# A change to a kernel

A Trainium2 kernel in Tile for eight cores. Each change is traced through the code before it is run; then its result is given, and at the end why.

## The inputs

From the reference program:

~~~python
kernel_name = 'mk_adaln_d1_jaxref_r4_1bcd97'
~~~

The reference program's inputs, by name, type and shape, before any split over the cores:

~~~text
L0_attn_x: bfloat16 [4, 1024, 256]
L0_attn_Wq_w: bfloat16 [256, 256]
L0_attn_Wq_b: bfloat16 [256]
L0_attn_Wk_w: bfloat16 [256, 256]
L0_attn_Wk_b: bfloat16 [256]
L0_attn_Wv_w: bfloat16 [256, 256]
L0_attn_Wv_b: bfloat16 [256]
L0_attn_Wo_w: bfloat16 [256, 256]
L0_attn_Wo_b: bfloat16 [256]
L0_ffn_cond: bfloat16 [4, 1024, 128]
L0_ffn_mask: bfloat16 [4, 1024]
L0_ffn_W_shared: bfloat16 [256, 256]
L0_ffn_W_expert: bfloat16 [256, 256]
L0_ffn_W_gate: bfloat16 [256, 7]
L0_ffn_bias: bfloat16 [256]
L0_c: bfloat16 [4, 256]
L0_wmod: bfloat16 [256, 1536]
~~~

## The kernel

This version passes the check below.

~~~python
from concourse import bass, mybir
from contextlib import ExitStack
BF = mybir.dt.bfloat16
F32 = mybir.dt.float32
U32 = mybir.dt.uint32
ALU = mybir.AluOpType
ACT = mybir.ActivationFunctionType
AX = mybir.AxisListType
ET = mybir.EngineType
def input_shard_spec():
    return {
        "L0_attn_x": (("core_a", "core_b"), None, None),
        "L0_c": (("core_a", "core_b"), None),
    }
def kernel(tc, ins, outs):
    nc = tc.nc
    x = ins["L0_attn_x"]
    out = outs[0]
    D, T, NT, H, S = 256, 1024, 4, 16, 16
    mm = nc.tensor.matmul
    hp = nc.gpsimd.partition_id() % 2
    h = nc.sync.partition_id() % 2
    with ExitStack() as ctx:
        cst = ctx.enter_context(tc.sbuf_pool(name="cst", bufs=1))
        wk = ctx.enter_context(tc.sbuf_pool(name="wk", bufs=2))
        pP = ctx.enter_context(tc.sbuf_pool(name="pP", bufs=6))
        xs = cst.tile([128, 8, D], BF, name="xs")
        rows = cst.tile([10, 128], BF, name="rows")
        w_nat = {n: cst.tile([128, 2, D], BF, name="n" + n) for n in ("q", "k", "v", "o", "s", "e")}
        wmod = cst.tile([128, 2, 6 * D], BF, name="wmod")
        xo = cst.tile([128, NT, D], BF, name="xo")
        W = {"q": ins["L0_attn_Wq_w"], "k": ins["L0_attn_Wk_w"], "v": ins["L0_attn_Wv_w"],
             "o": ins["L0_attn_Wo_w"], "s": ins["L0_ffn_W_shared"], "e": ins["L0_ffn_W_expert"]}
        xv = x[:].rearrange("o (j p) d -> p (o j) d", p=128)
        wmv = ins["L0_wmod"][:].rearrange("(c p) e -> p c e", p=128)
        bias_src = [ins["L0_c"][:].rearrange("o (r f) -> (o r) f", r=2)] + [
            ins[n][:].rearrange("(r f) -> r f", r=2)
            for n in ("L0_attn_Wq_b", "L0_attn_Wv_b", "L0_attn_Wo_b", "L0_ffn_bias")]
        CC, BQ, BV, BO, FB = 0, 2, 4, 6, 8
        def ldw(eng, n):
            eng.dma_start(out=w_nat[n][:], in_=W[n][:].rearrange("(c p) d -> p c d", p=128))
        def ldr(eng, k):
            eng.dma_start(out=rows[2 * k:2 * k + 2, :], in_=bias_src[k])
        ldr(nc.scalar, 0)
        nc.sync.dma_start(out=xs[:, 0:2, :], in_=xv[:, 0:2, :])
        nc.sync.dma_start(out=xs[:, 2:4, :], in_=xv[:, 2:4, :])
        ldw(nc.sync, "q")
        nc.sync.dma_start(out=wmod[:, :, 0:512], in_=wmv[:, :, 0:512])
        nc.scalar.preload_act_table_set("natural_log_exp_and_others")
        ldw(nc.sync, "k")
        ldr(nc.sync, 1)
        ldw(nc.sync, "v")
        nc.sync.dma_start(out=xs[:, 4:8, :], in_=xv[:, 4:8, :])
        for k in range(2, 5):
            ldr(nc.sync, k)
        nc.sync.dma_start(out=wmod[:, :, 512:1536], in_=wmv[:, :, 512:1536])
        ldw(nc.sync, "o")
        ldw(nc.sync, "s")
        ldw(nc.sync, "e")
        xov = x[:].rearrange("o (t p h) d -> p (o t) h d", p=128, h=2)
        nc.sync.dma_start(out=xo[:].rearrange("p t (h d) -> p t h d", h=1), in_=xov[:, :, bass.ds(h, 1), :])
        zero = cst.tile([128, 512], BF, name="zero")
        nc.vector.memset(zero[:].bitcast(U32), 0)
        ident = cst.tile([128, 128], BF, name="ident")
        nc.vector.memset(ident[:], 0.0)
        eoe = cst.tile([128, 3, 64], BF, name="eoe")
        nc.vector.memset(eoe[:], 0.0)
        hm8 = cst.tile([128, 8], BF, name="hm8")
        nc.vector.memset(hm8[:], 1.0)
        mhalf = cst.tile([128, 2], F32, name="mhalf")
        nc.vector.memset(mhalf[:], -0.5)
        lnv = cst.tile([128, 2], F32, name="lnv")
        epsc = cst.tile([128, 1], F32, name="epsc")
        nc.vector.memset(epsc[:], 1e-5)
        mfull = cst.tile([128, 65], BF, name="mfull")
        nc.vector.memset(mfull[:], 1.0)
        vaug = [cst.tile([128, 2, H, S + 1], BF, name=f"vaug{t}") for t in range(NT)]
        for t in range(NT):
            nc.vector.memset(vaug[t][:, :, :, S:S + 1], 1.0)
        ones = cst.tile([128, 128], BF, name="ones")
        nc.vector.memset(ones[:], 1.0)
        nc.gpsimd.affine_select(out=ident[:], in_=ident[:], compare_op=ALU.not_equal, fill=1.0, base=0,
                                pattern=[[-1, 128]], channel_multiplier=1)
        nc.gpsimd.affine_select(out=eoe[:, 0:2, :], in_=eoe[:, 0:2, :], compare_op=ALU.not_equal, fill=1.0,
                                base=0, pattern=[[-1, 2], [-2, 64]], channel_multiplier=1)
        nc.gpsimd.affine_select(out=hm8[:], in_=hm8[:], compare_op=ALU.is_ge, fill=0.0, base=0,
                                pattern=[[-16, 8]], channel_multiplier=1)
        nc.gpsimd.affine_select(out=hm8[:], in_=hm8[:], compare_op=ALU.is_ge, fill=0.0, base=15,
                                pattern=[[16, 8]], channel_multiplier=-1)
        swap = cst.tile([128, 128], BF, name="swap")
        pL = [cst.tile([128, H, 128], BF, name=f"pL{t}") for t in range(NT)]
        for t in range(2):
            nc.vector.memset(pL[t][:].bitcast(U32)[:, :, 32:64], 0)
        perm = cst.tile([128, 128], BF, name="perm")
        mask = cst.tile([128, 64], BF, name="mask")
        hm = cst.tile([128, 8, 128], BF, name="hm")
        hT = [[cst.tile([128, 256], BF, name=f"hT{t}{k}") for k in range(2)] for t in range(NT)]
        kT = [cst.tile([128, 2, 256], BF, name=f"kT{t}") for t in range(NT)]
        qP = [[cst.tile([128, 8, 128], BF, name=f"qP{t}{e}") for e in range(2)] for t in range(NT)]
        wT = {n: cst.tile([128, 2, D], BF, name="t" + n) for n in ("q", "k", "v", "o", "f", "f0")}
        modA = cst.tile([128, 4], F32, name="modA")
        mod = cst.tile([128, 8], F32, name="mod")
        SA, CA, GA, SB, CB, GB = 0, 2, 0, 2, 4, 6
        flat = "p a b -> p (a b)"
        def bn(src, st, mv, i):
            nc.vector.bn_stats(out=st[:, i, :], in_=src)
            nc.vector.bn_aggr(out=mv[:, i, :], in_=st[:, i, :])
        def rstd_act(dst, var, n):
            nc.scalar.activation(lnv[:, 0:n], var, ACT.Ln, bias=epsc[:])
            nc.scalar.activation(dst, lnv[:, 0:n], ACT.Exp, scale=-0.5)
        xh = [cst.tile([128, 2, D], BF, name=f"xh{t}") for t in range(NT)]
        rsd = [cst.tile([128, 2], F32, name=f"rsd{t}") for t in range(NT)]
        vep = [cst.tile([128, 2], F32, name=f"vep{t}") for t in range(NT)]
        nbs = cst.tile([128, NT, 2], F32, name="nbs")
        lnst = [(cst.tile([128, 2, 6], F32, name=f"st{t}"), cst.tile([128, 2, 2], F32, name=f"mv{t}")) for t in range(NT)]
        def norm_stat(t, i):
            nc.vector.bn_stats(out=lnst[t][0][:, i, :], in_=xs[:, 2 * t + 1 - i, :])
        def norm_aggr(t):
            for i in range(2):
                nc.vector.bn_aggr(out=lnst[t][1][:, i, :], in_=lnst[t][0][:, i, :])
        def norm_rs(t, act=False):
            var = lnst[t][1][:, :, 1]
            if act:
                return rstd_act(rsd[t][:], var, 2)
            nc.gpsimd.tensor_scalar(out=vep[t][:], in0=var, scalar1=1e-5, scalar2=0.0, op0=ALU.add, op1=ALU.add)
            nc.gpsimd.tensor_tensor(out=rsd[t][:], in0=vep[t][:], in1=mhalf[:], op=ALU.pow)
        def normalize(t, i, pool=False):
            mean, rs, src = lnst[t][1][:, i, 0:1], rsd[t][:, i:i + 1], xs[:, 2 * t + 1 - i, :]
            if not pool:
                nc.vector.tensor_scalar(out=xh[t][:, i, :], in0=src, scalar1=mean, scalar2=rs, op0=ALU.subtract, op1=ALU.mult)
                return
            nb = nbs[:, t, i:i + 1]
            nc.gpsimd.tensor_scalar(out=nb, in0=mean, scalar1=rs, scalar2=-1.0, op0=ALU.mult, op1=ALU.mult)
            nc.gpsimd.tensor_scalar(out=xh[t][:, i, :], in0=src, scalar1=rs, scalar2=nb, op0=ALU.mult, op1=ALU.add)
        def wtrans(p, src):
            for dc in range(2):
                for ec in range(2):
                    mm(p[:, dc * 256 + ec * 128: dc * 256 + ec * 128 + 128],
                       lhsT=src[:, ec, dc * 128:(dc + 1) * 128], rhs=ident[:], start=True, stop=True)
        def tposeT(t, kc, p):
            for i in range(2):
                mm(p[:, i * 128: i * 128 + 128], lhsT=xh[t][:, i, kc * 128:(kc + 1) * 128], rhs=perm[:], start=True, stop=True)
        def proj_k(t, ps):
            for et in range(2):
                for kc in range(2):
                    mm(ps[et][:, 0:256], lhsT=wT["k"][:, kc, et * 128:(et + 1) * 128],
                       rhs=hT[t][kc][:], start=(kc == 0), stop=(kc == 1))
        def proj_q(t, p):
            for et in range(2):
                for kc in range(2):
                    mm(p[:, et * 128:(et + 1) * 128], lhsT=wT["q"][:, kc, et * 128:(et + 1) * 128],
                       rhs=hT[t][kc][:].rearrange("p (j n) -> p j n", n=128)[:, :, 0:64], start=(kc == 0), stop=(kc == 1))
        def proj_v(t, p):
            for i in range(2):
                for kc in range(2):
                    mm(p[:, i * 256:(i + 1) * 256], lhsT=hT[t][kc][:, i * 128:(i + 1) * 128],
                       rhs=wT["v"][:, kc, :], start=(kc == 0), stop=(kc == 1))
        def evac_h(t, p, kc, act=False):
            dst, src = hT[t][kc][:], p[:, 0:256]
            if act:
                nc.scalar.activation(dst, src, ACT.Identity, scale=modA[:, CA + kc:CA + kc + 1],
                                     bias=modA[:, SA + kc:SA + kc + 1])
            else:
                nc.vector.tensor_scalar(out=dst, in0=src, scalar1=modA[:, CA + kc:CA + kc + 1],
                                        scalar2=modA[:, SA + kc:SA + kc + 1], op0=ALU.mult, op1=ALU.add)
        def evac_k(t, p, act=False):
            (nc.scalar.copy if act else nc.vector.tensor_copy)(kT[t][:].rearrange(flat), p[:])
        def evac_v(t, p, act=False):
            (nc.scalar.copy if act else nc.vector.tensor_copy)(
                vaug[t][:, :, :, 0:S], p[:].rearrange("p (j h s) -> p j h s", j=2, h=H))
        qb = [cst.tile([128, 2, 128], BF, name=f"qb{t}") for t in range(NT)]
        def evac_q(t, p):
            nc.vector.tensor_tensor(out=qb[t][:], in0=p[:, 0:256].rearrange("p (e n) -> p e n", e=2),
                                    in1=cols[:, BQ:BQ + 2].unsqueeze(2).broadcast_to([128, 2, 128]), op=ALU.add)
        def expand(t, et, lo=0, hi=8):
            nc.vector.tensor_tensor(out=qP[t][et][:, lo:hi, :], in0=qb[t][:, et, :].unsqueeze(1).broadcast_to([128, hi - lo, 128]),
                                    in1=hm[:, lo:hi, :], op=ALU.mult)
        def expand_pool(t, et):
            for hd in range(8):
                nc.gpsimd.tensor_scalar(out=qP[t][et][:, hd, :], in0=qb[t][:, et, :], scalar1=hmf[:, hd:hd + 1],
                                        scalar2=0.0, op0=ALU.mult, op1=ALU.add)
        banks = []
        for t in range(NT):
            full = [(t, "F", c, g) for c in range(2 * t) for g in range(4)]
            diag = [(t, "E", 2 * t + 1, g) for g in range(4)] + [(t, "L", 2 * t, g) for g in range(2)]
            if t < NT - 1:
                banks += full + diag
            else:
                banks += [b for b in full if b[3] < 2] + diag + [b for b in full if b[3] > 1]
        banks[:6] = [banks[k] for k in (0, 1, 4, 2, 3, 5)]
        SIZES = (1, 2, 2)
        units, i = [], 0
        while i < len(banks):
            n = min(SIZES[len(units) % 3], len(banks) - i)
            units.append(banks[i:i + n])
            i += n
        NU = len(units)
        first_of, last_of = {}, {}
        def half(b):
            return int(b[0] == NT - 1 and b[3] >= (1 if b[1] == "L" else 2))
        for b in banks:
            first_of.setdefault((b[0], half(b)), b)
            last_of[b[0], half(b)] = b
        def bank_et(b):
            return b[3] if b[1] == "L" else b[3] // 2
        def qk(u, st):
            for n, (t, kind, c, g) in enumerate(u):
                kc = slice((c % 2) * 128, (c % 2) * 128 + 128)
                if kind == "L":
                    et, rhs = g, qP[t][g][:, :, 0:64]
                else:
                    et, rhs = g // 2, qP[t][g // 2][:, 4 * (g % 2):4 * (g % 2) + 4, :]
                mm(st[:, n, :], lhsT=kT[c // 2][:, et, kc], rhs=rhs, start=True, stop=True)
        def runs(u):
            r, n = [], 0
            while n < len(u):
                m = n + 1
                while m < len(u) and (u[m][1] == "L") == (u[n][1] == "L"):
                    m += 1
                r.append((n, m))
                n = m
            return r
        def expo(u, st, pt):
            for n, m in runs(u):
                t, kind, c, g = u[n]
                if kind == "L":
                    nc.scalar.activation(pL[t][:, 8 * g:8 * g + 8 * (m - n), 0:64],
                                         st[:, n:m, :].rearrange("p n (h c) -> p (n h) c", c=64), ACT.Exp, scale=1.0 / 16.0)
                else:
                    nc.scalar.activation(pt[:, 4 * n:4 * m, :].rearrange(flat), st[:, n:m, :].rearrange(flat), ACT.Exp,
                                         scale=1.0 / 16.0)
        def masks(u, pt, eng):
            for n, (t, kind, c, g) in enumerate(u):
                if kind == "E" and (n == 0 or u[n - 1][1] != "E"):
                    m = 2 if len(u) > n + 1 and u[n + 1][1] == "E" else 1
                    v, k = pt[:, 4 * n:4 * n + 4 * m, 64:128], 4 * m
                elif kind == "L" and (n == 0 or u[n - 1][1] != "L"):
                    m = 2 if len(u) > n + 1 and u[n + 1][1] == "L" else 1
                    v, k = pL[t][:, 8 * g:8 * g + 8 * m, 0:64], 8 * m
                else:
                    continue
                eng.tensor_tensor(out=v, in0=v, in1=mask[:].unsqueeze(1).broadcast_to([128, k, 64]), op=ALU.mult)
        def pvb(b, n, pt):
            t, kind, c, g = b
            heads = range(8 * g, 8 * g + 8) if kind == "L" else range(4 * g, 4 * g + 4)
            key, o, h0 = (t, half(b)), obank, 0
            if half(b):
                o, h0 = M("O3"), 8
            for a, hd in enumerate(heads):
                lw = pL[t][:, hd, :] if kind == "L" else pt[:, 4 * n + a, :]
                mm(o[:, (hd - h0) * 17:(hd - h0 + 1) * 17], lhsT=lw, rhs=vaug[c // 2][:, c % 2, hd, :],
                   start=(b == first_of[key] and a == 0), stop=(b == last_of[key] and hd == heads[-1]), skip_group_check=True)
        rowR = cst.tile([128, 2, D], BF, name="rowR")
        rowF = cst.tile([128, 2, D], F32, name="rowF")
        fin = [cst.tile([128, D], BF, name=f"fin{t}") for t in range(NT)]
        every = [cst.tile([128, 8, D], BF, name=f"every{t}") for t in range(NT)]
        def modulate_mm(p, lo, hi):
            for m in range(lo, hi):
                for kc in range(2):
                    mm(p[:, m - lo:m - lo + 1], lhsT=wmod[:, kc, m * 128:(m + 1) * 128], rhs=sil[:, kc:kc + 1],
                       start=(kc == 0), stop=(kc == 1))
        wog = cst.tile([128, 2, D], BF, name="wog")
        wfg = cst.tile([128, 2, D], BF, name="wfg")
        wse = cst.tile([128, 2, D], F32, name="wse")
        bb = cst.tile([128, 4], F32, name="bb")
        rb = cst.tile([128, 4], BF, name="rb")
        cvs = cst.tile([128, 4], F32, name="cvs")
        dg = cst.tile([128, 4, 128], BF, name="dg")
        tl = {}
        per_t = lambda n, shape, dt: [cst.tile(shape, dt, name=f"{n}{t}") for t in range(NT)]
        ri_all = cst.tile([128, NT, H], F32, name="ri_all")
        ri = [ri_all[:, t, :] for t in range(NT)]
        SAFE = 1e25
        okc = cst.tile([128, NT, H], F32, name="okc")
        oks = cst.tile([128, 2], BF, name="oks")
        okall = cst.tile([128, 8, 2], BF, name="okall")
        flag = cst.tile([1, 2], U32, name="flag")
        fsum = cst.tile([1, 2], F32, name="fsum")
        on = per_t("on", [128, D], BF)
        oT = per_t("oT", [128, 2, 128], BF)
        st2 = per_t("lst", [128, 6], F32)
        mv2 = per_t("lmv", [128, 2], F32)
        ve2 = per_t("lve", [128, 1], F32)
        rs2 = per_t("lrs", [128, 1], F32)
        h2 = per_t("h2", [128, D], BF)
        hT2 = per_t("hTT", [128, 2, 128], BF)
        xb = per_t("xb", [128, D], F32)
        x1 = per_t("x1", [128, D], F32)
        x1b = per_t("x1b", [128, D], F32)
        cst6 = cst.tile([128, 3, 6], F32, name="cst6")
        cmv = cst.tile([128, 3, 2], F32, name="cmv")
        wTc = cst.tile([128, 2, D], BF, name="wTc")
        xc = cst.tile([128, D], BF, name="xc")
        xcT = cst.tile([128, 2, 128], BF, name="xcT")
        x1r = cst.tile([128, D], F32, name="x1r")
        sgn = cst.tile([128, 2, 2], F32, name="sgn")
        def transpose2(p, src, idm):
            for c in range(2):
                mm(p[:, c * 128:(c + 1) * 128], lhsT=src[:, c * 128:(c + 1) * 128], rhs=idm[:], start=True, stop=True)
        def proj(p, act, w):
            for c in range(2):
                mm(p[:, 0:256], lhsT=act[:, c, :], rhs=w[:, c, :], start=(c == 0), stop=(c == 1))
        def wo(t, p):
            wo_rest(t, p)
            wo_main(t, p)
        def wo_rest(t, p):
            x = p[:, 0:256]
            mm(x, lhsT=ident[:], rhs=xo[:, t, :], start=True, stop=False, skip_group_check=True)
            mm(x, lhsT=ones[:], rhs=rowR[:, 0, :], start=False, stop=False, skip_group_check=True)
        def wo_main(t, p):
            x = p[:, 0:256]
            for c in range(2):
                mm(x, lhsT=oT[t][:, c, :], rhs=wT["o"][:, c, :], start=False, stop=(c == 1), skip_group_check=True)
        def ffn(t, p):
            x = p[:, 0:256]
            mm(x, lhsT=ones[:], rhs=rowR[:, 1, :], start=False, stop=False, skip_group_check=True)
            for c in range(2):
                mm(x, lhsT=hT2[t][:, c, :], rhs=wT["f"][:, c, :], start=False, stop=(c == 1), skip_group_check=True)
        def rowcols(p):
            for k, w in ((0, "o"), (1, "f0")):
                for ec in range(2):
                    for kc in range(2):
                        mm(p[:, 2 * k + ec:2 * k + ec + 1], lhsT=wT[w][:, kc, ec * 128:(ec + 1) * 128],
                           rhs=rb[:, 2 * k + kc:2 * k + kc + 1], start=(kc == 0), stop=(kc == 1))
        def rowsum(p):
            for k in range(2):
                mm(p[:, k * 256:(k + 1) * 256], lhsT=ones[:], rhs=dg[:, 2 * k:2 * k + 2, :].rearrange(flat), start=True, stop=True)
        def send(t):
            cc.remote_dma_broadcast_einops(every[t][:], fin[t][:], remote_sem=cc.sems[t], repeat="R p f -> S p R f")
            cc.wait_inc(cc.sems[t], 16, acquire=[every[t][:]])
            store(t, every[t])
        PIECES = [(0, 16), (16, 48), (48, 80), (80, 112), (112, 128)]
        every3 = [cst.tile([b - a, 8, D], BF, name=f"every3{k}") for k, (a, b) in enumerate(PIECES)]
        def send_rows(t, k):
            a, b = PIECES[k]
            sem = cc.sems[NT + 1 + k] if k else cc.sems[t]
            cc.remote_dma_broadcast_einops(every3[k][:], fin[t][a:b, :], remote_sem=sem, repeat="R p f -> S p R f")
            cc.wait_inc(sem, 16, acquire=[every3[k][:]])
            (nc.sync, nc.scalar)[k % 2].dma_start(out=out[:].rearrange("b (t p h) e -> t p b (h e)", p=128, h=2)[t, a:b],
                                                  in_=every3[k][:].rearrange("p (b h) e -> p b (h e)", h=2))
        nmask = cst.tile([128, 2, 128], BF, name="nmask")
        mx = cst.tile([128, 2], F32, name="mx")
        pS = cst.tile([128, T], BF, name="pS")
        pST = cst.tile([128, 8, 128], BF, name="pST")
        again = [cst.tile([128, 8, D], BF, name=f"again{t}") for t in range(NT)]
        def store(t, src):
            nc.sync.dma_start(out=out[:].rearrange("b (t p h) e -> t p b (h e)", p=128, h=2)[t],
                              in_=src[:].rearrange("p (b h) e -> p b (h e)", h=2))
        def row_sums_ok():
            nc.vector.tensor_scalar(out=okc[:], in0=ri_all[:], scalar1=1.0 / SAFE, scalar2=SAFE, op0=ALU.max, op1=ALU.min)
            nc.vector.tensor_tensor(out=okc[:], in0=okc[:], in1=ri_all[:], op=ALU.is_equal)
            nc.vector.tensor_reduce(out=oks[:], in_=okc[:].rearrange("p t h -> p (t h)").unsqueeze(1).broadcast_to([128, 2, NT * H]),
                                    axis=AX.X, op=ALU.min)
            cc.remote_dma_broadcast_einops(okall[:], oks[:], remote_sem=cc.sems[NT], repeat="R p f -> S p R f")
            cc.wait_inc(cc.sems[NT], 16, acquire=[okall[:]])
        def count_flags(p):
            mm(p[0:1, 0:16], lhsT=ones[:, 0:1], rhs=okall[:].rearrange(flat), start=True, stop=True)
            nc.vector.tensor_reduce(out=fsum[:, 0:1], in_=p[0:1, 0:16], axis=AX.X, op=ALU.add)
            nc.vector.tensor_scalar(out=flag[:, 0:1], in0=fsum[:, 0:1], scalar1=2047.5, scalar2=None, op0=ALU.is_lt)
        def tail_plain(t, m0, m1):
            ov = obank[:, 0:272].rearrange("p (h s) -> p h s", s=17)
            nc.vector.reciprocal(ri[t], ov[:, :, 16])
            nc.vector.tensor_tensor(out=on[t][:].rearrange("p (h s) -> p h s", s=16), in0=ov[:, :, 0:16],
                                    in1=ri[t].unsqueeze(2).broadcast_to([128, H, 16]), op=ALU.mult)
            transpose2(m0, on[t], swap)
            nc.vector.tensor_copy(oT[t][:].rearrange(flat), m0[:, 0:256])
            wo(t, m1)
            bn(m1[:, 0:256], st2[t][:].unsqueeze(1), mv2[t][:].unsqueeze(1), 0)
            rstd_act(rs2[t][:], mv2[t][:, 1:2], 1)
            nc.vector.tensor_scalar(out=h2[t][:], in0=m1[:, 0:256], scalar1=mv2[t][:, 0:1], scalar2=rs2[t][:],
                                    op0=ALU.subtract, op1=ALU.mult)
            transpose2(m0, h2[t], ident)
            nc.vector.tensor_copy(hT2[t][:].rearrange(flat), m0[:, 0:256])
            ffn(t, m1)
            nc.vector.tensor_copy(fin[t][:], m1[:, 0:256])
        def redo():
            m0, m1 = mbank
            v = nc.vector
            BIG = 1e38
            v.memset(nmask[:], 0.0)
            v.memset(nmask[:, 0, 64:128], -BIG)
            for j in range(2):
                v.tensor_scalar(out=nmask[:, j, 64 * j:64 * j + 64], in0=mask[:], scalar1=-1.0, scalar2=BIG, op0=ALU.add, op1=ALU.mult)
            sc = sbuf[2][:].rearrange("p a b -> p (a b)")
            tr = sbuf[1][:].rearrange("p a b -> p (a b)")
            for t in range(NT):
                n = 256 * (t + 1)
                for hd in range(H):
                    et = hd // 8
                    for c in range(t + 1):
                        mm(sc[:, c * 256:(c + 1) * 256], lhsT=qP[t][et][:, hd % 8, :], rhs=kT[c][:, et, :], start=True, stop=(c < t),
                           skip_group_check=True)
                    for j in range(2):
                        mm(sc[:, n - 256 + j * 128:n - 128 + j * 128], lhsT=nmask[:, j, :], rhs=ident[:], start=False, stop=True,
                           skip_group_check=True)
                    v.tensor_reduce(out=mx[:, 0:1], in_=sc[:, 0:n], axis=AX.X, op=ALU.max)
                    v.tensor_scalar(out=mx[:, 1:2], in0=mx[:, 0:1], scalar1=-1.0 / 16.0, scalar2=None, op0=ALU.mult)
                    nc.scalar.activation(pS[:, 0:n], sc[:, 0:n], ACT.Exp, bias=mx[:, 1:2], scale=1.0 / 16.0)
                    for j in range(2 * (t + 1)):
                        mm(tr[:, j * 128:(j + 1) * 128], lhsT=pS[:, j * 128:(j + 1) * 128], rhs=ident[:], start=True, stop=True)
                    v.tensor_copy(pST[:].rearrange(flat)[:, 0:n], tr[:, 0:n])
                    for j in range(2 * (t + 1)):
                        mm(obank[:, hd * 17:(hd + 1) * 17], lhsT=pST[:, j, :], rhs=vaug[j // 2][:, j % 2, hd, :],
                           start=(hd == 0 and j == 0), stop=(hd == H - 1 and j == 2 * t + 1), skip_group_check=True)
                tail_plain(t, m0, m1)
            sem = cc.sems[NT + 1]
            for t in range(NT):
                cc.remote_dma_broadcast_einops(again[t][:], fin[t][:], remote_sem=sem, repeat="R p f -> S p R f")
            cc.wait_inc(sem, 16 * NT, acquire=[e[:] for e in again])
            for t in range(NT):
                store(t, again[t])
        with tc.collective(replica_groups=[list(range(8))], shared_outs=[e[:] for e in every] + [okall[:]] + [e[:] for e in again + every3], sems=NT + 1 + len(PIECES)) as cc, \
                tc.manual_schedule(engines={ET.PE, ET.Activation, ET.DVE, ET.Pool, ET.SP}):
            nc.gpsimd.tensor_copy(eoe[:, 2, :], eoe[:, 0, :])
            nc.gpsimd.tensor_copy(perm[:], eoe[:].rearrange("p a b -> p (a b)")[:, bass.ds(hp * 64, 128)])
            psA = tc.psum_pool(name="psA", bufs=1)
            with psA as pool0:
                A = [pool0.tile([128, 512], F32, name=f"A{k}") for k in range(8)]
                def warm(n, w=512):
                    for _ in range(n):
                        mm(A[7][:, 0:w], lhsT=zero[:, 0:128], rhs=zero[:, 0:w], start=True, stop=True)
                cols = cst.tile([128, 4], F32, name="cols")
                cols2 = cst.tile([128, 6], F32, name="cols2")
                hmf = cst.tile([128, 8], F32, name="hmf")
                sg = cst.tile([128, 2], F32, name="sg")
                sil = cst.tile([128, 2], BF, name="sil")
                pc = A[6]
                nc.scalar.copy(hm[:], hm8[:].unsqueeze(2).broadcast_to([128, 8, 128]))
                nc.gpsimd.tensor_copy(hmf[:], hm8[:])
                nc.gpsimd.affine_select(out=mfull[0:64, 0:64], in_=mfull[0:64, 0:64], compare_op=ALU.is_ge, fill=0.0,
                                        base=0, pattern=[[1, 64]], channel_multiplier=-1)
                nc.gpsimd.affine_select(out=mfull[64:128, :], in_=mfull[64:128, :], compare_op=ALU.is_ge, fill=0.0,
                                        base=-1, pattern=[[1, 65]], channel_multiplier=-1)
                nc.gpsimd.tensor_copy(mask[0:64, :], mfull[0:64, 0:64])
                nc.gpsimd.tensor_copy(mask[64:128, :], mfull[64:128, bass.ds(hp, 64)])
                nc.gpsimd.tensor_copy(swap[:, 0:64], ident[:, 64:128])
                nc.gpsimd.tensor_copy(swap[:, 64:128], ident[:, 0:64])
                warm(5)
                mm(pc[:, 0:2], lhsT=rows[0:2, :], rhs=ident[0:2, 0:2], start=True, stop=True)
                nc.scalar.activation(sg[:], pc[:, 0:2], ACT.Exp, scale=-1.0)
                for i in range(2):
                    norm_stat(0, i)
                norm_aggr(0)
                norm_rs(0, act=True)
                norm_stat(1, 0)
                nc.vector.tensor_scalar_add(sg[:], sg[:], 1.0)
                nc.vector.reciprocal(sg[:], sg[:])
                nc.vector.tensor_tensor(out=sil[:], in0=sg[:], in1=pc[:, 0:2], op=ALU.mult)
                for i in range(2):
                    normalize(0, i)
                warm(1)
                wtrans(A[0], w_nat["q"])
                nc.scalar.copy(wT["q"][:].rearrange(flat), A[0][:])
                warm(1)
                modulate_mm(A[5], 0, 4)
                norm_stat(1, 1)
                nc.vector.tensor_copy(modA[:, SA:SA + 2], A[5][:, SA:SA + 2])
                nc.vector.tensor_scalar_add(modA[:, CA:CA + 2], A[5][:, CA:CA + 2], 1.0)
                for kc in range(2):
                    tposeT(0, kc, A[2 + kc])
                norm_aggr(1)
                for kc in range(2):
                    evac_h(0, A[2 + kc], kc, act=(kc == 0))
                wtrans(A[1], w_nat["k"])
                nc.scalar.copy(wT["k"][:].rearrange(flat), A[1][:])
                norm_rs(1)
                warm(1)
                mm(pc[:, 0:4], lhsT=rows[0:4, :], rhs=ident[0:4, 0:4], start=True, stop=True)
                nc.vector.tensor_copy(cols[:], pc[:, 0:4])
                proj_q(0, A[4])
                evac_q(0, A[4])
                expand(0, 0, 0, 4)
                wtrans(A[6], w_nat["v"])
                proj_k(0, [A[5], A[7]])
                for et, p in ((0, A[5]), (1, A[7])):
                    nc.scalar.copy(kT[0][:, et, :], p[:, 0:256])
                nc.scalar.copy(wT["v"][:].rearrange(flat), A[6][:])
            psX = ctx.enter_context(tc.psum_pool(name="psX", bufs=1, reuse_waits="tile"))
            sbuf = [psX.tile([128, n, 512], F32, name=f"s{k}") for k, n in enumerate(SIZES)]
            obank = psX.tile([128, 512], F32, name="obank")
            mbank = [psX.tile([128, 512], F32, name=f"m{k}") for k in range(2)]
            NP = 8
            pbuf = [cst.tile([128, 8, 128], BF, name=f"p{k}") for k in range(NP)]
            ops, order = {}, []
            P, A_, V, G = "PE", "ACT", "DVE", "POOL"
            LAT = {P: 205, A_: 175, V: 150, G: 110}
            def op(name, eng, dur, deps, fn, alloc=None, free=None, due=None, alt=None, rel=0.0):
                ops[name] = dict(rel=rel, eng=eng, dur=dur, deps=list(deps), fn=fn, alloc=alloc, free=free, due=due, alt=alt)
                order.append(name)
            where = {}
            on_act = lambda name: where.get(name, ops[name]["eng"]) == A_
            on_pool = lambda name: where.get(name, ops[name]["eng"]) == G
            copier = lambda name: nc.scalar.copy if on_act(name) else nc.vector.tensor_copy
            mslot = {}
            M = lambda key: mbank[mslot[key]]
            Mh = lambda key: [mbank[mslot[key]][:, 0:256], mbank[mslot[key]][:, 256:512]]
            def stage_ops(t):
                if t > 1:
                    for i in range(2):
                        op(f"bn{i}{t}", V, 335, [], lambda i=i: norm_stat(t, i))
                    op(f"ag{t}", V, 155, [f"bn0{t}", f"bn1{t}"], lambda: norm_aggr(t))
                    op(f"rs{t}", G, 950, [f"ag{t}"], lambda: norm_rs(t, act=on_act(f"rs{t}")), alt=(A_, 426))
                for i in range(2):
                    op(f"xh{i}{t}", V, 256, [f"rs{t}"] if t > 1 else [], lambda i=i: normalize(t, i, on_pool(f"xh{i}{t}")),
                       alt=(G, 860), rel=15000.0)
                for kc in range(2):
                    op(f"T{kc}{t}", P, 132, [f"xh0{t}", f"xh1{t}"], lambda kc=kc: tposeT(t, kc, M(f"T{kc}{t}")), alloc=f"T{kc}{t}")
                    op(f"hT{kc}{t}", V, 452, [f"T{kc}{t}"], lambda kc=kc: evac_h(t, M(f"T{kc}{t}"), kc, act=on_act(f"hT{kc}{t}")),
                       free=f"T{kc}{t}", alt=(A_, 451))
                hts = [f"hT0{t}", f"hT1{t}"]
                op(f"Q{t}", P, 264, hts, lambda: proj_q(t, M(f"Q{t}")), alloc=f"Q{t}")
                op(f"qb{t}", V, 335, [f"Q{t}"], lambda: evac_q(t, M(f"Q{t}")), free=f"Q{t}")
                for et in range(2):
                    qp = lambda et=et: (expand_pool if on_pool(f"qP{t}{et}") else expand)(t, et)
                    if t == 3:
                        op(f"qP{t}{et}", G, 2720, [f"qb{t}"], qp, alt=(V, 602))
                    else:
                        op(f"qP{t}{et}", V, 602, [f"qb{t}"], qp, alt=(G, 2720))
                op(f"K{t}", P, 525, hts, lambda: proj_k(t, Mh(f"K{t}")), alloc=f"K{t}")
                op(f"kT{t}", V, 598, [f"K{t}"], lambda: evac_k(t, M(f"K{t}"), act=on_act(f"kT{t}")), free=f"K{t}", alt=(A_, 478))
                op(f"V{t}", P, 525, hts, lambda: proj_v(t, M(f"V{t}")), alloc=f"V{t}")
                op(f"vt{t}", V, 598, [f"V{t}"], lambda: evac_v(t, M(f"V{t}"), act=on_act(f"vt{t}")), free=f"V{t}", alt=(A_, 478))
            for t in range(2, NT):
                op(f"pz{t}", G, 455, [], lambda t=t: nc.gpsimd.memset(pL[t][:].bitcast(U32)[:, :, 32:64], 0), due=24000 + 4000 * t)
            op("qP00", V, 335, [], lambda: expand(0, 0, 4, 8))
            op("qP01", V, 602, [], lambda: expand(0, 1))
            op("V0", P, 525, [], rel=16640, fn=lambda: proj_v(0, M("V0")), alloc="V0")
            op("vt0", A_, 478, ["V0"], lambda: evac_v(0, M("V0"), act=on_act("vt0")), free="V0", alt=(V, 598))
            for t in range(1, NT):
                stage_ops(t)
            def half_norm(c, o):
                nc.vector.reciprocal(ri[NT - 1][:, 8 * c:8 * c + 8], o[:, 0:136].rearrange("p (h s) -> p h s", s=17)[:, :, 16])
            def half_on(c, o):
                nc.vector.tensor_tensor(out=on[NT - 1][:, c * 128:c * 128 + 128].rearrange("p (h s) -> p h s", s=16),
                                        in0=o[:, 0:136].rearrange("p (h s) -> p h s", s=17)[:, :, 0:16],
                                        in1=ri[NT - 1][:, 8 * c:8 * c + 8].unsqueeze(2).broadcast_to([128, 8, 16]), op=ALU.mult)
            def half_T(c, p):
                mm(p[:, 0:128], lhsT=on[NT - 1][:, c * 128:c * 128 + 128], rhs=swap[:], start=True, stop=True)
            prev_pv = None
            for k, u in enumerate(units):
                deps = [f"exp{k - 3}"] if k >= 3 else []
                for b in u:
                    t, c = b[0], b[2]
                    if t > 0:
                        deps.append(f"qP{t}{bank_et(b)}")
                    elif k:
                        deps.append(f"qP0{bank_et(b)}")
                    if c // 2 > 0:
                        deps.append(f"kT{c // 2}")
                op(f"qk{k}", P, 263 * len(u), deps, lambda k=k: qk(units[k], sbuf[k % 3]))
                deps = [f"qk{k}"] + ([f"exp{k - 1}"] if k else [])
                if k >= NP:
                    deps += [f"pv{k - NP}_{n}" for n in range(len(units[k - NP]))]
                op(f"exp{k}", A_, sum(427 * (m - n) + 52 for n, m in runs(u)), deps,
                   lambda k=k: expo(units[k], sbuf[k % 3], pbuf[k % NP]))
                ms = [b for b in u if b[1] != "F"]
                if ms:
                    pool = ms[0][0] == 0 or (ms[0][0] == 1 and ms[0][1] == "E")
                    n_el = sum(256 if b[1] == "E" else 512 for b in ms)
                    one, two = (G, n_el * 2.08 + 60), (V, n_el * 0.53 + 70)
                    op(f"mk{k}", *(one if pool else two), [f"exp{k}"],
                       lambda k=k: masks(units[k], pbuf[k % NP], nc.gpsimd if on_pool(f"mk{k}") else nc.vector),
                       alt=two if pool else one)
                for n, b in enumerate(u):
                    t = b[0]
                    deps = [f"mk{k}" if ms else f"exp{k}", f"vt{b[2] // 2}"] + ([prev_pv] if prev_pv else [])
                    if b[1] == "L" and t > 1:
                        deps.append(f"pz{t}")
                    if b == first_of[t, 0] and t > 0:
                        deps.append(f"on{t - 1}")
                    op(f"pv{k}_{n}", P, (8 if b[1] == "L" else 4) * 25.5, deps,
                       lambda k=k, n=n, b=b: pvb(b, n, pbuf[k % NP]), alloc="O3" if b == first_of.get((t, 1)) else None)
                    prev_pv = f"pv{k}_{n}"
                    if b == last_of[t, 0] and t == NT - 1:
                        op("ri3a", V, 120, [prev_pv], lambda: half_norm(0, obank))
                        op("on3a", V, 202, ["ri3a"], lambda: half_on(0, obank))
                        op("t13a", P, 66, ["on3a"], lambda: half_T(0, M("t13a")), alloc="t13a")
                        op("oT3a", V, 198, ["t13a"], lambda: copier("oT3a")(oT[NT - 1][:, 0, :], M("t13a")[:, 0:128]), free="t13a",
                           alt=(A_, 156))
                    if b == last_of[t, 0] and t < NT - 1:
                        lastpv = prev_pv
                        ov = obank[:, 0:272].rearrange("p (h s) -> p h s", s=17)
                        op(f"ri{t}", V, 165, [lastpv], lambda t=t: nc.vector.reciprocal(ri[t], ov[:, :, 16]))
                        op(f"on{t}", V, 335, [f"ri{t}"], lambda t=t: nc.vector.tensor_tensor(
                            out=on[t][:].rearrange("p (h s) -> p h s", s=16), in0=ov[:, :, 0:16],
                            in1=ri[t].unsqueeze(2).broadcast_to([128, H, 16]), op=ALU.mult))
            op("rc", P, 60, [], rel=15000, fn=lambda: mm(M("rc")[:, 0:10], lhsT=rows[:], rhs=ident[0:10, 0:10], start=True, stop=True), alloc="rc")
            op("cols2", V, 75, ["rc"], lambda: nc.vector.tensor_copy(cols2[:], M("rc")[:, 4:10]), free="rc")
            op("wse", G, 1105, [], rel=18050, fn=lambda: nc.gpsimd.tensor_tensor(out=wse[:], in0=w_nat["s"][:], in1=w_nat["e"][:], op=ALU.add))
            op("md", P, 400, [], rel=16900, fn=lambda: modulate_mm(M("md"), 4, 12), alloc="md")
            op("mod", V, 75, ["md"], lambda: nc.vector.tensor_copy(mod[:], M("md")[:, 0:8]), free="md")
            def gates():
                gv = mod[:].rearrange("p (a b) -> p a b", b=2)[:, 0::3, :]
                e = nc.gpsimd
                e.tensor_scalar(out=sgn[:], in0=gv, scalar1=0.0, scalar2=2.0, op0=ALU.is_ge, op1=ALU.mult)
                e.tensor_scalar(out=sgn[:], in0=sgn[:], scalar1=-1.0, scalar2=0.0, op0=ALU.add, op1=ALU.add)
                e.tensor_tensor(out=gv, in0=gv, in1=sgn[:], op=ALU.mult)
                e.tensor_scalar(out=gv, in0=gv, scalar1=0.25, scalar2=0.0, op0=ALU.max, op1=ALU.add)
                e.tensor_tensor(out=gv, in0=gv, in1=sgn[:], op=ALU.mult)
                e.tensor_scalar(out=mod[:, CB:CB + 2], in0=mod[:, CB:CB + 2], scalar1=1.0, scalar2=0.0, op0=ALU.add, op1=ALU.add)
                e.tensor_tensor(out=bb[:, 0:2], in0=mod[:, GA:GA + 2], in1=cols2[:, 2:4], op=ALU.mult)
                e.tensor_tensor(out=bb[:, 2:4], in0=mod[:, GB:GB + 2], in1=cols2[:, 4:6], op=ALU.mult)
            op("gates", G, 1750, ["mod", "cols2"], gates)
            def scaled(dst, src, g):
                for ec in range(2):
                    nc.vector.tensor_scalar(out=dst[:, ec, :], in0=src[:, ec, :], scalar1=mod[:, g + ec:g + ec + 1],
                                            scalar2=None, op0=ALU.mult)
            op("wog", V, 400, ["gates"], rel=17300, fn=lambda: scaled(wog, w_nat["o"], GA))
            op("wfg", V, 500, ["gates", "wse"], lambda: scaled(wfg, wse, GB))
            def diag():
                for k in range(4):
                    nc.vector.tensor_scalar(out=dg[:, k, :], in0=ident[:], scalar1=cvs[:, k:k + 1], scalar2=None, op0=ALU.mult)
            def rowbias():
                nc.vector.tensor_copy(rb[:, 0:2], cols2[:, 0:2])
                nc.vector.tensor_copy(rb[:, 2:4], mod[:, SB:SB + 2])
            op("rb", V, 150, ["mod", "cols2"], rowbias)
            op("tWo", P, 264, ["wog"], lambda: wtrans(M("tWo"), wog), alloc="tWo")
            op("wTo", V, 598, ["tWo"], lambda: copier("wTo")(wT["o"][:].rearrange(flat), M("tWo")[:]), free="tWo", alt=(A_, 478))
            op("tWf", P, 264, ["wfg"], lambda: wtrans(M("tWf"), wfg), alloc="tWf")
            op("wTf0", V, 598, ["tWf"], lambda: copier("wTf0")(wT["f0"][:].rearrange(flat), M("tWf")[:]), free="tWf", alt=(A_, 478))
            def wtf():
                for kc in range(2):
                    nc.gpsimd.tensor_scalar(out=wT["f"][:, kc, :], in0=wT["f0"][:, kc, :], scalar1=mod[:, CB + kc:CB + kc + 1],
                                            scalar2=0.0, op0=ALU.mult, op1=ALU.add)
            op("wTf", G, 890, ["wTf0"], wtf)
            op("cv", P, 210, ["wTo", "wTf0", "rb"], lambda: rowcols(M("cv")), alloc="cv")
            op("cvs", V, 75, ["cv", "gates"], lambda: nc.vector.tensor_tensor(out=cvs[:], in0=M("cv")[:, 0:4], in1=bb[:], op=ALU.add),
               free="cv")
            op("dg", V, 680, ["cvs"], diag)
            op("rsum", P, 264, ["dg"], lambda: rowsum(M("rsum")), alloc="rsum")
            op("rowF", V, 598, ["rsum"], lambda: copier("rowF")(rowF[:].rearrange(flat), M("rsum")[:]), free="rsum", alt=(A_, 478))
            op("rowR", G, 600, ["rowF"], lambda: nc.gpsimd.tensor_scalar(
                out=rowR[:].rearrange(flat), in0=rowF[:].rearrange(flat), scalar1=1.0 / 128.0, scalar2=0.0, op0=ALU.mult,
                op1=ALU.add))
            def wstat():
                for kc in range(2):
                    nc.vector.bn_stats(out=cst6[:, kc, :], in_=wT["o"][:, kc, :])
                for kc in range(2):
                    nc.vector.bn_aggr(out=cmv[:, kc, :], in_=cst6[:, kc, :])
            def wcen():
                for kc in range(2):
                    nc.vector.tensor_scalar(out=wTc[:, kc, :], in0=wT["o"][:, kc, :], scalar1=cmv[:, kc, 0:1], scalar2=None,
                                            op0=ALU.subtract)
            def xstat():
                nc.vector.bn_stats(out=cst6[:, 2, :], in_=xb[NT - 1][:])
                nc.vector.bn_aggr(out=cmv[:, 2, :], in_=cst6[:, 2, :])
            op("wst", V, 820, ["wTo"], wstat)
            op("wcen", V, 400, ["wst"], wcen, due=50000)
            op("xst", V, 540, ["xb3"], xstat)
            op("xcen", V, 200, ["xst"], lambda: nc.vector.tensor_scalar(
                out=xc[:], in0=xb[NT - 1][:], scalar1=cmv[:, 2, 0:1], scalar2=None, op0=ALU.subtract), due=50000)
            for t in range(NT):
                op(f"xb{t}", G, 623, ["rowF"], lambda t=t: nc.gpsimd.tensor_tensor(out=xb[t][:], in0=xo[:, t, :], in1=rowF[:, 0, :],
                                                                                op=ALU.add))
            for t in range(NT - 1):
                def tops(t):
                    op(f"t1{t}", P, 131, [f"on{t}"], lambda: transpose2(M(f"t1{t}"), on[t], swap), alloc=f"t1{t}")
                    op(f"oT{t}", V, 331, [f"t1{t}"], lambda: copier(f"oT{t}")(oT[t][:].rearrange(flat), M(f"t1{t}")[:, 0:256]),
                       free=f"t1{t}", alt=(A_, 263))
                    op(f"x{t}", P, 262, [f"oT{t}", "wTo"], lambda: proj(M(f"x{t}"), oT[t], wT["o"]), alloc=f"x{t}")
                    op(f"x1{t}", V, 335, [f"x{t}", f"xb{t}"], lambda: nc.vector.tensor_tensor(
                        out=x1[t][:], in0=M(f"x{t}")[:, 0:256], in1=xb[t][:], op=ALU.add), free=f"x{t}")
                    op(f"x1b{t}", G, 680, [f"x1{t}"], lambda: nc.gpsimd.tensor_tensor(out=x1b[t][:], in0=x1[t][:], in1=rowF[:, 1, :],
                                                                                   op=ALU.add))
                    op(f"lb{t}", V, 335, [f"x1{t}"], lambda: nc.vector.bn_stats(out=st2[t][:], in_=x1[t][:]))
                    op(f"la{t}", V, 75, [f"lb{t}"], lambda: nc.vector.bn_aggr(out=mv2[t][:], in_=st2[t][:]))
                    def rstd2():
                        if on_act(f"lr{t}"):
                            return rstd_act(rs2[t][:], mv2[t][:, 1:2], 1)
                        nc.gpsimd.tensor_scalar(out=ve2[t][:], in0=mv2[t][:, 1:2], scalar1=1e-5, scalar2=0.0, op0=ALU.add, op1=ALU.add)
                        nc.gpsimd.tensor_tensor(out=rs2[t][:], in0=ve2[t][:], in1=mhalf[:, 0:1], op=ALU.pow)
                    op(f"lr{t}", G, 780, [f"la{t}"], rstd2, alt=(A_, 426))
                    op(f"h2{t}", V, 323, [f"lr{t}"], lambda: nc.vector.tensor_scalar(
                        out=h2[t][:], in0=x1[t][:], scalar1=mv2[t][:, 0:1], scalar2=rs2[t][:], op0=ALU.subtract, op1=ALU.mult))
                    op(f"t2{t}", P, 131, [f"h2{t}"], lambda: transpose2(M(f"t2{t}"), h2[t], ident), alloc=f"t2{t}")
                    op(f"hTT{t}", V, 331, [f"t2{t}"], lambda: copier(f"hTT{t}")(hT2[t][:].rearrange(flat), M(f"t2{t}")[:, 0:256]),
                       free=f"t2{t}", alt=(A_, 263))
                    op(f"f{t}", P, 262, [f"hTT{t}", "wTf"], lambda: proj(M(f"f{t}"), hT2[t], wT["f"]), alloc=f"f{t}")
                    op(f"fin{t}", V, 335, [f"f{t}", f"x1b{t}"], lambda: nc.vector.tensor_tensor(
                        out=fin[t][:], in0=M(f"f{t}")[:, 0:256], in1=x1b[t][:], op=ALU.add), free=f"f{t}",
                       due=(42000, 46000, 50000)[t])
                    op(f"send{t}", G, 60, [f"fin{t}"], lambda: send(t))
                tops(t)
            ORDER = """
                xh01@POOL xh11 pz2 qk0 qP00 T11:1 pz3 bn12 exp0 T01:0 bn02 qk1 hT11@ACT qP01 hT01@ACT ag2 qk2 bn13 exp1
                rs2 bn03 Q1:0 mk0@DVE V0:1 qb1 exp2 wse qk3 qP10 K1:0 vt0 xh02 xh12@POOL qk4 qP11 exp3 pv0_0 rc:1 kT1
                exp4 qk6 mk2 qk5 mk1@DVE T02:0 cols2 qk7 exp5 ag3 mk3 hT02 pv1_0 T12:1 pv1_1 exp6 pv2_0 hT12 pv2_1 qk8
                rs3 exp7 pv3_0 Q2:1 ri0 qk9 exp8 xh03@POOL on0 V1:0 qb2 qk10 qP20 exp9 qk11 exp10 qP21 qk12 md:1 mk8@DVE
                exp11 pv4_0 qk13 mk10@DVE xh13 pv4_1 mod pv5_0 pv5_1 rb gates pv6_0 exp12 pv7_0 vt1 T13:1 qk14 exp13
                mk9@DVE T03:0 mk11 qk15 pv7_1 pv8_0 exp14 pv8_1 pv9_0 pv10_0 pv10_1 wog pv11_0 pv11_1 qk16 exp15 ri1 wfg
                hT13@ACT qk18 on1 qk17 exp16 hT03 pv12_0 K2:1 exp17 qk19 kT2 Q3:0 exp18 qk20 qb3 exp19 pv13_0 qP31@DVE
                pv13_1 qP30 pv14_0 pv14_1 pv15_0 pv16_0 tWo:0 exp20 qk22 wTo qk21 tWf:1 wst exp21 qk23 exp22 V2:0 wTf0
                qk24 vt2 pv16_1 exp23 wTf qk25 wcen cv:1 exp24 pv17_0 mk22@POOL pv17_1 mk23 pv18_0 pv19_0 qk26 exp25 cvs
                dg qk27 pv19_1 mk24@POOL t10:1 pv20_0 exp26 pv20_1 mk25 rsum:0 qk28 rowF@ACT qk29 oT0@ACT xb0 pv21_0
                exp27 pv22_0 x0:1 pv22_1 exp28 xb1 K3:0 x10 qk30 lb0 x1b0 t11:1 kT3@ACT pv23_0 pv23_1 la0 pv24_0 oT1 lr0
                exp29 pv25_0 x1:1 ri2 qk31 xb2 h20 exp30 qk32 x11 rowR exp31 on2 qk33 lb1 t20:1 xb3 pv25_1 t12:0 pv26_0
                exp32 la1 pv26_1 hTT0 pv27_0 lr1 xst f0:1 qk34 oT2@ACT fin0 x1b1 exp33 x2:0 mk32 h21 qk35 exp34 send0
                mk33 x12 t21:1 qk36 hTT1@ACT pv28_0 lb2 x1b2 pv28_1 pv29_0 exp35 pv29_1 f1:1 la2 mk34 qk37 fin1 exp36
                pv30_0 xcen pv31_0 send1 pv31_1 mk35 qk38 lr2@ACT qk39 exp37 h22 pv32_0 V3:1 t22:0 exp38 vt3 qk40 hTT2
                exp39 pv32_1 pv33_0 f2:0 exp40 qk41 fin2 qk42 send2 exp41 pv34_0:0 pv34_1 qk43 pv35_0 pv35_1 pv36_0 ri3a
                exp42 pv37_0 pv37_1 on3a pv38_0 pv38_1 exp43 pv39_0 t13a:1 pv40_0 pv40_1 pv41_0 oT3a pv41_1 pv42_0
                pv43_0
            """
            for word in ORDER.split():
                word, _, e = word.partition("@")
                n, _, k = word.partition(":")
                if k:
                    mslot[ops[n]["alloc"]] = int(k)
                if e:
                    where[n] = e
                ops[n]["fn"]()
            assert len(ORDER.split()) == len(ops)
            t = NT - 1
            mo, m1 = mbank[mslot["O3"]], mbank[1 - mslot["O3"]]
            m2, m3, m0 = (sbuf[(NU + k) % 3][:, 0, :] for k in range(3))
            def keep_warm(n):
                for _ in range(n):
                    mm(obank[:], lhsT=zero[:, 0:128], rhs=zero[:], start=True, stop=True)
            def wo_part(c):
                mm(m1[:, 0:256], lhsT=oT[t][:, c, :], rhs=wT["o"][:, c, :], start=False, stop=(c == 1), skip_group_check=True)
            def xc_part(c):
                for e in range(2):
                    mm(m2[:, e * 128:(e + 1) * 128], lhsT=wTc[:, c, e * 128:(e + 1) * 128], rhs=oT[t][:, c, :], start=False,
                       stop=(c == 1 and e == 1), skip_group_check=True)
            wo_rest(t, m1)
            for e in range(2):
                mm(m2[:, e * 128:(e + 1) * 128], lhsT=xc[:, e * 128:(e + 1) * 128], rhs=ident[:], start=(e == 0), stop=False,
                   skip_group_check=True)
            wo_part(0)
            xc_part(0)
            half_norm(1, mo)
            half_on(1, mo)
            half_T(1, m3)
            nc.scalar.copy(oT[t][:, 1, :], m3[:, 0:128])
            keep_warm(2)
            row_sums_ok()
            wo_part(1)
            xc_part(1)
            keep_warm(2)
            nc.scalar.copy(xcT[:].rearrange(flat), m2[:, 0:256])
            nc.vector.bn_stats(out=st2[t][:], in_=m1[:, 0:256])
            nc.vector.bn_aggr(out=mv2[t][:], in_=st2[t][:])
            rstd_act(rs2[t][:], mv2[t][:, 1:2], 1)
            nc.vector.tensor_tensor(out=x1r[:], in0=m1[:, 0:256], in1=rowF[:, 1, :], op=ALU.add)
            proj(m0, xcT, wT["f"])
            nc.vector.scalar_tensor_tensor(out=fin[t][:], in0=m0[:, 0:256], scalar=rs2[t][:], in1=x1r[:], op0=ALU.mult, op1=ALU.add)
            count_flags(m1)
            for k in range(len(PIECES)):
                send_rows(t, k)
            unsafe = nc.values_load(flag[0:1, 0:1], min_val=0, max_val=1)
            with tc.If(unsafe != 0, preferred_fallthrough_block=False):
                redo()
~~~

## The check

Each version is built for the chip and then run in the instruction-level simulator with its race detector on. The run must end, and the outputs must be finite and agree with the reference within bounds. A version can fail by a data race, a semaphore race, a deadlock, NaN or inf, wrong values, a read of memory that it has not written, or a refusal by the build. The simulator fills memory that was never written with NaN and refuses most reads of bytes that still belong to an earlier tile. Tile gives a tile its slot at its first write; tiles of one tag take their slots in the order in which the code first writes them, while other ready work may be reordered; a deadlock over slots is found when the kernel is built.

## Change 1, to the kernel above

~~~diff
--- before.py
+++ after.py
@@ -70,6 +70,8 @@
         mhalf = cst.tile([128, 2], F32, name="mhalf")
         nc.vector.memset(mhalf[:], -0.5)
         lnv = cst.tile([128, 2], F32, name="lnv")
+        ebase = cst.tile([128, 1], F32, name="ebase")
+        nc.vector.memset(ebase[:], 1.0644944589178593)
         epsc = cst.tile([128, 1], F32, name="epsc")
         nc.vector.memset(epsc[:], 1e-5)
         mfull = cst.tile([128, 65], BF, name="mfull")
@@ -223,7 +225,9 @@
         def expo(u, st, pt):
             for n, m in runs(u):
                 t, kind, c, g = u[n]
-                if kind == "L":
+                if len(u) == 1 and kind == "F" and t == 2 and g == 1:
+                    nc.gpsimd.tensor_tensor(out=pt[:, 0:4, :].rearrange(flat), in0=ebase[:].broadcast_to([128, 512]), in1=st[:, 0, :], op=ALU.pow)
+                elif kind == "L":
                     nc.scalar.activation(pL[t][:, 8 * g:8 * g + 8 * (m - n), 0:64],
                                          st[:, n:m, :].rearrange("p n (h c) -> p (n h) c", c=64), ACT.Exp, scale=1.0 / 16.0)
                 else:
~~~

### Trace

1. Hunk one adds `ebase`, a [128, 1] F32 tile in `cst`, filled by `nc.vector.memset(ebase[:], 1.0644944589178593)`; it adds 4 bytes per partition before padding. Hunk two adds a first branch to `expo`: for a one-bank unit with `kind == "F"`, `t == 2`, `g == 1`, a GpSimd `tensor_tensor` with `ALU.pow` writes `pt[:, 0:4, :]` from `ebase` and `st[:, 0, :]`. `st` is `sbuf[k % 3]`, a tile of the pool `psX`.

2. Is the constant right? exp(1/16) = 1 + 0.0625 + 0.001953125 + 0.0000406901 + 0.00000063578 + ..., which is about 1.0644944589. So `ebase ** s` equals exp(s/16), the value which the removed path gives with `scale=1.0 / 16.0`. The arithmetic is sound.

3. Is `ebase` written before it is read? The memset stands beside `mhalf`'s on the vector queue, before the collective block, and the read comes inside `expo` much later. Tile tracks the dependency between engines. No unwritten read arises here.

4. Does the branch ever fire? `SIZES = (1, 2, 2)`, so unit k has size 1 when k % 3 == 0. Banks by t: t=0 has no full banks, 4 E and 2 L, so 6 (indices 0 to 5). t=1 has 2*4 = 8 full and 6 diagonal, so indices 6 to 19. t=2 has 4*4 = 16 full and 6 diagonal, so indices 20 to 41. t=3 has 24 full and 6 diagonal, so 42 to 71. The total is 72. The reorder `banks[:6]` touches only t=0.

5. Five banks go into each three units, so the single units start at bank index 5j: 0, 5, 10, 15, 20, 25, 30, 35, 40. For t=2 the full banks lie at 20 + 4c + g with g the remainder. Index 20 is c=0 g=0; 25 is c=1 g=1; 30 is c=2 g=2; 35 is c=3 g=3; 40 is diagonal. Index 25 meets the condition: it is unit k = 3*5 = 15, with u = [(2, "F", 1, 1)].

6. Unit 15 appears in `ORDER` as `qk15` and `exp15`, so its `fn` runs `expo(units[15], sbuf[0], pbuf[7])`. `runs(u)` yields (0, 1), and the new branch is taken exactly once.

7. Which memory is `sbuf[0]`? Despite its name it comes from `sbuf = [psX.tile([128, n, 512], F32, name=f"s{k}") ...]`, and `psX` is `tc.psum_pool(name="psX", ...)`. It is also the target of `mm(st[:, n, :], ...)` in `qk`. So `in1=st[:, 0, :]` is a PSUM operand.

8. May GpSimd read it? The Trainium skill's page on PSUM states that GpSimd can access PSUM neither for reading nor for writing, and that any GpSimd operation with a PSUM operand fails the compiler back end's verifier. The instruction names `nc.gpsimd` explicitly, so no engine choice can move it elsewhere. The other Pool operations in the kernel take SBUF operands: `masks` works on `pt` or `pL`, `expand_pool` on `qb`, and `wtf` on `wT`. The new one stands alone in taking matmul output straight from a bank.

9. The remaining operands: `ebase[:].broadcast_to([128, 512])` is an SBUF read with free step 0, and `pt` is an SBUF BF16 write. `pow` as a Pool `tensor_tensor` op is already used in `norm_rs` with a per-element exponent. None of these adds a fault ahead of the PSUM one.

10. Ordering: `pv15_0` reads `pbuf[7]` after `exp15`, and `qk18` overwrites `sbuf[0]` after its reader; both would be cross-engine dependencies which Tile tracks by tile access. The Pool queue before it holds `mk9@DVE`'s neighbours such as `gates`, whose inputs `mod` and `cols2` come from DVE work earlier in `ORDER`; nothing there waits on `exp15`. No cycle shows.

11. Space: `ebase` is tiny, and the total cannot be formed cheaply from the printed lines with every pool; growth is at most one padded slot.

12. Weighing: the math is right, the order is tracked, and the branch fires at unit 15 on every schedule. The operand from PSUM on GpSimd is certain, and it is met when the instruction is built or verified, before any simulated run. The forecast is that the build refuses the kernel.

Verdict before the run: the build refuses it (chance of passing: 3 in 100).

### Result

The version was refused by the build.

~~~text
ValueError: I-694 (InstTensorTensor): ins[1], tensor 's0_427', is in PSUM, which the Pool engine (nc.gpsimd) cannot read or write, and the compiler refuses it. Issue this instruction on nc.vector or nc.scalar, or give it a tensor in SBUF
~~~

## Trying a fix

Steps 7 and 8 found this fault. The message's `ins[1]` is `in1=st[:, 0, :]`, and `s0_427` is `sbuf[0]`, named `s0` in the PSUM pool `psX`. The Pool `pow` needs the scores in SBUF, so a float32 copy on `nc.vector` has to come first.

~~~diff
--- before.py
+++ after.py
@@ -73,4 +73,5 @@
         ebase = cst.tile([128, 1], F32, name="ebase")
         nc.vector.memset(ebase[:], 1.0644944589178593)
+        sraw = cst.tile([128, 512], F32, name="sraw")
         epsc = cst.tile([128, 1], F32, name="epsc")
         nc.vector.memset(epsc[:], 1e-5)
@@ -227,5 +228,6 @@
                 t, kind, c, g = u[n]
                 if len(u) == 1 and kind == "F" and t == 2 and g == 1:
-                    nc.gpsimd.tensor_tensor(out=pt[:, 0:4, :].rearrange(flat), in0=ebase[:].broadcast_to([128, 512]), in1=st[:, 0, :], op=ALU.pow)
+                    nc.vector.tensor_copy(sraw[:], st[:, 0, :])
+                    nc.gpsimd.tensor_tensor(out=pt[:, 0:4, :].rearrange(flat), in0=ebase[:].broadcast_to([128, 512]), in1=sraw[:], op=ALU.pow)
                 elif kind == "L":
                     nc.scalar.activation(pL[t][:, 8 * g:8 * g + 8 * (m - n), 0:64],
~~~

VectorE may read PSUM, and the Pool instruction then has only SBUF operands. `qk15` precedes the copy and `qk18` follows it, so tracked dependencies order both uses of `s0`. `sraw` is written once and adds 2 KiB per partition to roughly 187 KiB, below about 208 KiB. Float32 keeps the exponent exact before the BF16 output. What remains is a hidden refusal of the broadcast base or of the output type under `pow`; a pass is likely. Chance of passing: 87 in 100.

The patched version passed the check.

The run confirms that the copy on `nc.vector` makes the operand legal and that the simulated result stays within the bounds with no race; the patched version was not run on a chip. The patch cures the fault and keeps the `pow` on `nc.gpsimd`. It gives up the direct read of the scores, adding `sraw` and one VectorE instruction that the Pool instruction waits for. No other printed Pool instruction takes a PSUM operand.

## Why change 1 failed

The deciding rule is in the message and in the Trainium skill's PSUM page: the Pool engine can neither read nor write PSUM, and an instruction with such an operand is refused before any run. Before the change this bank's scores were read by `nc.scalar.activation(..., ACT.Exp, scale=1.0 / 16.0)` alone, on ScalarE, which may read PSUM.

On a chip. The build refuses this version, so no program exists and nothing reaches a chip.

The trace in hindsight. Steps 7 and 8 decided it, and both hold. Step 5's rule that the single units start at index 5j misses the last unit, 43, which is cut short to the one bank 71; that bank belongs to t=3, so it cannot meet the condition. The refusal came before any run, so the numerics of step 2 and the ordering of step 10 were not run for the version with change 1. The patched version ran the same `pow` with the same constant, reading a copy of the scores, and passed; the order it ran includes that copy.

To carry over. When a change moves work to `nc.gpsimd`, trace each operand back to the pool that made it, whatever the variable is called, and check by hand that a narrow condition is reached: one PSUM operand is enough for the build to refuse the kernel.
